# A change to a kernel

A Trainium2 kernel in raw Bass. Each change is traced through the code before it is run; then its result is given, and at the end why.

## The inputs

The reference program's inputs, by name, type and shape:

~~~text
x: float32 [128, 128, 64]
adj: float32 [128, 128, 128]
nodemask: float32 [128, 128]
L0_gnn_W1: float32 [128, 192]
L0_gnn_b1: float32 [192]
L0_gnn_W2: float32 [192, 64]
L0_gnn_b2: float32 [64]
L1_gnn_W0: float32 [64, 128]
L1_gnn_b0: float32 [128]
L1_gnn_W1: float32 [128, 128]
L1_gnn_b1: float32 [128]
L1_gnn_W2: float32 [128, 128]
L1_gnn_b2: float32 [128]
L1_gnn_Wout: float32 [128, 64]
L1_gnn_bout: float32 [64]
L2_gnn_weight: float32 [64, 64]
L2_gnn_bias: float32 [64]
L2_gnn_gamma: float32 [64]
L2_gnn_beta: float32 [64]
L3_gnn_t: float32 []
L3_gnn_W1: float32 [128, 64]
L3_gnn_b1: float32 [64]
L3_gnn_W2: float32 [64, 64]
L3_gnn_b2: float32 [64]
L3_gnn_E1: float32 [128, 64]
L3_gnn_be1: float32 [64]
L3_gnn_E2: float32 [64, 1]
L3_gnn_be2: float32 [1]
~~~

## The kernel

This version passes the check below. Parts that the changes do not touch are left out, as marked.

~~~python
import concourse.bass as bass
from concourse import mybir
from contextlib import ExitStack
F32 = mybir.dt.float32
F16 = mybir.dt.float16
I32 = mybir.dt.int32
ALU = mybir.AluOpType
ACT = mybir.ActivationFunctionType
AX = mybir.AxisListType
def gnn_stack_kernel(nc, a, out):
    B, N, F = a["x"].shape
    H = a["L0_gnn_W2"].shape[0]
# ... lines 13 to 28 left out
    XC = 512
    NXC = B * F // XC
    GX = XC // F
    ctx = ExitStack()
    with ctx:
        def sb(name, shape, dt=F32):
            return ctx.enter_context(nc.sbuf_tensor(name, shape, dt))
# ... lines 36 to 73 left out
        beta = sb("beta", [N, F])
# ... lines 75 to 85 left out
        var = sb("var", [N, B])
        dif = sb("dif", [N, B])
        msum = sb("msum", [N, B])
        std = sb("std", [N, B])
# ... lines 90 to 139 left out
        SLOT = (1, 2, 4, 5)
# ... lines 141 to 145 left out
        stat = acc[:, 2, GS * F:GS * F + 6 * F].rearrange("p (k f) -> p k f", f=F)
# ... lines 147 to 183 left out
        loads = [
# ... lines 185 to 190 left out
            (gamma[:, :], spread(a["L2_gnn_gamma"], F)), (beta[:, :], spread(a["L2_gnn_beta"], F)),
# ... lines 192 to 204 left out
        every = slice(0, B)
        halves = (slice(0, B // 2), slice(B // 2, B))
        most, last_ones = slice(0, 3 * B // 4), slice(3 * B // 4, B)
        def layernorm_std(act, n, cols=every):
            act.wait_ge(s_var64, n)
            nc.scalar.activation(std[:, cols], var[:, cols], ACT.Sqrt, bias=eps_col[:, 0:1], scale=1.0 / F)\
              .then_inc(s_std, 1)
        def layernorm_var(dve, n, cols=every):
            v = nc.vector
            m0, q0, m1, q1 = (bn6[:, cols, k] for k in (1, 2, 4, 5))
            v.tensor_tensor(msum[:, cols], m0, m1, ALU.add)
            v.tensor_tensor(dif[:, cols], m0, m1, ALU.subtract)
            v.tensor_tensor(var[:, cols], q0, q1, ALU.add).then_inc(s_lnstep, 1)
            dve.wait_ge(s_lnstep, 2 * n - 1)
            v.scalar_tensor_tensor(out=dif[:, cols], in0=dif[:, cols], scalar=F / 4.0, in1=dif[:, cols],
                                   op0=ALU.mult, op1=ALU.mult).then_inc(s_lnstep, 1)
            dve.wait_ge(s_lnstep, 2 * n)
            v.tensor_tensor(var[:, cols], var[:, cols], dif[:, cols], ALU.add).then_inc(s_var64, 1)
        def layernorm_rstd(dve, n, cols=every):
            v = nc.vector
            dve.wait_ge(s_std, n)
            v.reciprocal(rstd[:, cols], std[:, cols]).then_inc(s_rstd, 1)
            dve.wait_ge(s_rstd, n)
            v.scalar_tensor_tensor(out=nmr[:, cols], in0=msum[:, cols], scalar=-0.5, in1=rstd[:, cols],
                                   op0=ALU.mult, op1=ALU.mult).then_inc(s_ln, 1)
# ... lines 230 to 280 left out
        def unit(pair, first, count):
            return slots[:, pair * SU * SW:(pair + 1) * SU * SW].rearrange("p (t c) -> p t c", c=SW)[:, first:first + count, 0:H]
# ... lines 283 to 318 left out
        def pe_host_ranks(pe, g, p):
# ... lines 320 to 324 left out
            for q in range(GS):
                cols = slice(q * N, (q + 1) * N)
                nc.tensor.matmul(pA3[:, cols], rankT[:, cols], host[:, p, cols], start=False, stop=(q == GS - 1))
            for q in range(GS):
                cols = slice(q * N, (q + 1) * N)
                last = nc.tensor.matmul(pH[:, cols], host[:, p, cols], ident16[:, :], start=True, stop=True)
# ... lines 331 to 449 left out
        def act_rank(act, g, p, first, count):
            act.wait_ge(s_rank, g + 1)
            for t in range(first, first + count):
                last = nc.scalar.activation(rs[:, p, :, t, :], pA3[:, :].rearrange("p (q j) -> p q j", q=GS),
                                            ACT.Copy, bias=-float(t))
            if first + count == SC:
                last.then_inc(s_rs, 1)
        def act_rank_nodes(act, g):
            act.wait_ge(s_rkT, g + 1)
            act.wait_ge(s_first, g + 1)
            for q in range(GS):
                cols = slice(q * N, (q + 1) * N)
                last = nc.scalar.activation(rankT[:, cols], pA3[:, cols], ACT.Identity, bias=shift[:, q:q + 1])
# ... lines 463 to 510 left out
        def dve_rows(dve, g):
            v = nc.vector
            dve.wait_ge(s_dc, g + 1)
            v.scalar_tensor_tensor(out=over[:, :, :], in0=pSmall[:, 0:GS].unsqueeze(2).broadcast_to([N, GS, NC]),
                                   scalar=1.0 / SS, in1=cand[:, :].unsqueeze(1).broadcast_to([N, GS, NC]),
                                   op0=ALU.mult, op1=ALU.subtract).then_inc(s_nop, 1)
            v.tensor_scalar(degp[:, :], pSmall[:, 0:GS], float(SS - 1), None, ALU.add).then_inc(s_degp, 1)
            dve.wait_ge(s_nop, 9 * g + 1)
            v.tensor_scalar(rounded[:, :, :], over[:, :, :], 1.0 / SS, WHOLE, ALU.max, ALU.add).then_inc(s_nop, 1)
# ... lines 520 to 526 left out
        def dve_count_full(dve, g):
            v = nc.vector
            dve.wait_ge(s_nop, 9 * g + 3)
            v.tensor_reduce(nfull[:, :], over[:, :, :], AX.X, ALU.add).then_inc(s_nop, 1)
        def dve_own(dve, g):
            v = nc.vector
            dve.wait_ge(s_nop, 9 * g + 4)
            v.tensor_scalar(chunks[:, ds(g * GS, GS)], nfull[0:1, :], 1.0, None, ALU.add)
            v.tensor_scalar(own[:, :], nfull[:, :], float(SC), float(SC * MINC), ALU.mult, ALU.add).then_inc(s_nop, 1)
# ... lines 536 to 540 left out
        def dve_pieces(dve, g):
            v = nc.vector
            dve.wait_ge(s_nop, 9 * g + 6)
            v.tensor_scalar(least[:, :], left[:, :], float(SS - 1), -1.0, ALU.max, ALU.add).then_inc(s_nop, 1)
            dve.wait_ge(s_nop, 9 * g + 7)
            v.tensor_scalar(whole[:, :], least[:, :], 1.0 / SS, WHOLE, ALU.mult, ALU.add).then_inc(s_nop, 1)
            dve.wait_ge(s_nop, 9 * g + 8)
            v.tensor_scalar(pieces[:, :], whole[:, :], WHOLE, None, ALU.subtract).then_inc(s_pieces, 1)
        def dve_pads(dve, g, p):
            v = nc.vector
            dve.wait_ge(s_pieces, g + 1)
            v.scalar_tensor_tensor(out=pad[:, :], in0=pieces[:, :], scalar=-float(SS), in1=left[:, :],
                                   op0=ALU.mult, op1=ALU.add).then_inc(s_nop, 1)
        def dve_neg_pads(dve, g, p):
            v = nc.vector
            dve.wait_ge(s_nop, 9 * g + 9)
            v.tensor_scalar(neg_pad[:, p, :], pad[:, :], -float(SS - 1), 1.0 / SU, ALU.add, ALU.mult).then_inc(s_n, 1)
        def dve_first_rows(dve, g, p):
# ... lines 559 to 561 left out
            nc.vector.tensor_tensor(end[:, :], pSmall[:, 0:GS], pieces[:, :], ALU.add)
            nc.vector.scalar_tensor_tensor(out=shift[:, :], in0=pSmall[:, 0:GS], scalar=float(SS), in1=own[:, :],
                                           op0=ALU.mult, op1=ALU.subtract).then_inc(s_first, 1)
# ... lines 565 to 571 left out
        def dve_host_rows(dve, g, p):
            dve.wait_ge(s_from, g + 1)
            nc.vector.tensor_tensor(host[:, p, :], host[:, p, :], inside, ALU.mult).then_inc(s_host, 1)
# ... lines 575 to 587 left out
        def dve_half(k, q):
            sums = acc[:, q, :].rearrange("p (t h) -> p t h", t=SU)
            nc.vector.scalar_tensor_tensor(out=sums, in0=unit((q + k) % 2, 0, SU), scalar=0.0, in1=sums,
                                           op0=ALU.min, op1=ALU.add).then_inc(s_free[k], 1)
# ... lines 592 to 629 left out
        def dve_update(dve, b):
# ... lines 631 to 633 left out
            nc.vector.tensor_tensor(xb, pU, xb, ALU.add).then_inc(s_x0, 1)
# ... lines 635 to 641 left out
        def pool_sum(pool, b, g, q, total, first):
# ... lines 643 to 646 left out
            if not (known(b) and b == B - 1):
                pool.reg_add(first, total, 1)
                pool.wait_ge(s_D, first)
            else:
                pool.reg_add(first, total, B)
                pool.wait_ge(s_free[1], first)
            nc.gpsimd.tensor_tensor(acc[:, q, 0:2 * H], acc[:, q, 0:2 * H], acc[:, q, 2 * H:4 * H], ALU.add)
            shared = acc2[:, q % 2, :]
            nc.gpsimd.tensor_tensor(shared[:, 0:H], shared[:, 0:H], shared[:, H:2 * H], ALU.add).then_inc(s_half, 1)
            pool.wait_ge(s_half, b + 1)
            nc.gpsimd.tensor_tensor(hm2[:, q % 2, 0:H], shared[:, 0:H], shared[:, 2 * H:3 * H], ALU.add).then_inc(s_hm, 1)
        with nc.Block() as block:
# ... lines 659 to 730 left out
            def _(act):
# ... lines 732 to 734 left out
                nc.scalar.activation(std[:, 0:1], eps_col[:, 0:1], ACT.Sqrt)
# ... lines 736 to 786 left out
            def _(dve):
# ... lines 788 to 815 left out
                v.tensor_scalar(row_slots[0:1, :], row_i[0:1, :], -float(SS), None, ALU.mult)
                settled(v.tensor_scalar(cand[:, :], cand_i[:, :], float(SC) / SS, -1.0 / SS, ALU.mult, ALU.add))
# ... lines 818 to 827 left out
                settled(v.tensor_tensor(wac[0:F, 0:H], w1a[:, :], w1b[:, :], ALU.add))
                v.tensor_copy(wac[0:F, H:2 * H], w1b[:, :])
                settled(v.tensor_scalar(wac[:, 0:H], wac[:, 0:H], -1.0, None, ALU.mult))
# ... lines 831 to 839 left out
                settled(v.tensor_reduce(cnt_col[:, :], bank[1][:, 0:B], AX.X, ALU.add))
# ... lines 841 to 845 left out
                v.tensor_scalar(unscale[:, :], wexp[:, :], -(2.0 ** -8), None, ALU.mult)
                settled(v.reciprocal(wscale[:, :], wexp[:, :]))
                settled(v.tensor_scalar(wscale[:, :], wscale[:, :], 2.0 ** 8, None, ALU.mult))
                settled(v.tensor_scalar(wac[:, :], wac[:, :], wscale[0:F + 1, :], None, ALU.mult))
# ... lines 850 to 908 left out
            def _(pool):
# ... lines 910 to 937 left out
                first = pool.alloc_register("pool_next_difference")
# ... lines 939 to 941 left out
                def step(b, g, u, q, nxt, p, use):
                    if not (known(b) and b + 2 >= B):
                        pool_low(pool, b + 2, (q + 2) % GS)
                    pool_sum(pool, b, g, q, total, first)
# ... lines 946 to 970 left out
        with nc.Block() as block:
            @block.tensor
            def _(pe):
# ... lines 974 to 978 left out
                with pe.Fori(0, NI) as i:
                    for st in range(ST):
                        for u in range(2):
# ... lines 982 to 989 left out
                            for q in range(GS if st != 1 else 0):
                                cols = slice(q * N, (q + 1) * N)
                                if st == 0:
                                    last = nc.tensor.matmul(ps[0:F + 1, cols], h1[:, u, q, :],
                                                            adjT[:, ds((b0 + q) * N, N)], start=True, stop=True)
                                elif st in (3, 5):
                                    last = nc.tensor.matmul(ps[:, cols], msg[:, u, cols],
                                                            adjT[:, ds((b0 + q) * N, N)], start=True, stop=True)
                                elif st in (2, 4):
                                    w = l1w1 if st == 2 else l1w2
                                    last = nc.tensor.matmul(ps[:, cols], hid[:, u, cols], w[:, :], start=True, stop=True)
                                else:
                                    last = nc.tensor.matmul(ps[:, q * F:(q + 1) * F], hid[:, u, cols], l1wo[:, :],
# ... lines 1003 to 1030 left out
            def _(pool):
# ... lines 1032 to 1034 left out
                with pool.Fori(0, NI) as i:
                    for u in range(2):
                        pool.wait_ge(s_p1[u], ST * i + ST - 1)
                        adj_g = adjT[:, ds(grp(u, i) * GS * N, GS * N)].rearrange("p (q j) -> p q j", q=GS)
                        g.tensor_tensor(adj_g, adj_g, ident[:, :].unsqueeze(1).broadcast_to([N, GS, N]), ALU.add)
            @block.vector
            def _(dve):
# ... lines 1042 to 1047 left out
                def pair_stats(i, first, count):
                    for e in range(first, first + count):
                        last = stats(2 * GS * i + e)
                    return last
                def group_pair(i, before):
                    for st in (2, 4):
                        for u in range(2):
                            dve.wait_ge(s_p1[u], ST * i + st + 1)
                            bias = l1b1 if st == 2 else l1b2
                            nc.vector.tensor_tensor(
                                msg[:, u, :].rearrange("p (q d) -> p q d", q=GS),
                                l1_bank(u, st)[:, :].rearrange("p (q d) -> p q d", q=GS),
                                bias[:, :].unsqueeze(1).broadcast_to([N, GS, D1]), ALU.add).then_inc(s_c1[u], 1)
# ... lines 1061 to 1068 left out
                    for u in range(2):
                        dve.wait_ge(s_p1[u], ST * i + ST)
                        nc.vector.tensor_tensor(up3[u], l1_bank(u, ST - 1)[:, 0:GS * F].rearrange("p (q f) -> p q f", q=GS),
                                                l1bo[:, :].unsqueeze(1).broadcast_to([N, GS, F]), ALU.add)\
                          .then_inc(s_c1[u], 1)
                    for u in range(2):
                        dve.wait_ge(s_c1[u], ST * i + ST)
                        nc.vector.tensor_tensor(up3[u], up3[u],
                                                nm[:, ds(GS * grp(u, i), GS)].unsqueeze(2).broadcast_to([N, GS, F]),
                                                ALU.mult).then_inc(s_t1[u], 1)
                    for u in range(2):
                        xg = x[:, ds(GS * grp(u, i) * F, GS * F)]
                        dve.wait_ge(s_t1[u], 2 * i + 1)
                        nc.vector.tensor_tensor(xg, xg, upd[:, u, :], ALU.add).then_inc(s_t1[u], 1)
# ... lines 1083 to 1111 left out
        with nc.Block() as block:
            @block.tensor
            def _(pe):
                def neighbours(i, u):
                    pe.wait_ge(s_hn2[u], i + 1)
                    for q in range(GS):
                        odd = q % 2
                        first = (SLOT[q] - 1 + odd) * F
                        last = nc.tensor.matmul(bank[4 * u][:, (q // 2) * N:(q // 2 + 1) * N],
                                                hn[:, u, first:first + 2 * F],
# ... lines 1122 to 1144 left out
                    for q in range(GS):
                        norm_graph(s_hn2[u], u, GS * u, q, q == GS - 1)
                layernorm_std(act, 6, last_ones)
                act.wait_ge(s_ln, 6)
                with act.Fori(0, NI - 1) as i:
                    for u in range(2):
                        act.wait_ge(s_agg2[u], i + 1)
                        for q in range(GS):
                            norm_graph(s_hn2[u], u, GS * grp(u, i + 1), q, q == GS - 1)
            @block.vector
            def _(dve):
                v = nc.vector
                dve.wait_ge(s_bn1, NI)
                layernorm_var(dve, 6, last_ones)
                layernorm_rstd(dve, 6, last_ones)
                def copy_sums(i, u):
                    dve.wait_ge(s_agg2[u], i + 1)
                    v.tensor_copy(msg[:, u, 0:2 * N], bank[4 * u][:, 0:2 * N]).then_inc(s_aggs2[u], 1)
                def write_y(i, u):
                    b0 = GS * grp(u, i)
                    dve.wait_ge(s_lin2[u], i + 1)
                    v.tensor_tensor(y[:, ds(b0 * F, GS * F)].rearrange("p (q f) -> p q f", q=GS),
                                    bank[4 * u + 1][:, 0:GS * F].rearrange("p (q f) -> p q f", q=GS),
                                    l2b[:, :].unsqueeze(1).broadcast_to([N, GS, F]), ALU.add).then_inc(s_y2[u], 1)
                def stats_y(i, u):
                    b0 = GS * grp(u, i)
                    dve.wait_ge(s_y2[u], i + 1)
                    for q in range(GS):
                        last = v.bn_stats(bn6[:, ds(b0 + q, 1), :].rearrange("p a t -> p (a t)"),
                                          y[:, ds((b0 + q) * F, F)])
                    return last
                def pair(i):
                    for u in range(2):
                        ahead = following(i, u)
                        if ahead is not None:
                            copy_sums(*ahead)
                        before = preceding(i, u)
                        if before is not None:
                            stats_y(*before)
                        write_y(i, u)
                copy_sums(0, 0)
                pairs(dve, pair)
                stats_y(NI - 1, 1).then_inc(s_sq, 1)
                m0, q0, m1, q1 = (bn6[:, :, k] for k in (1, 2, 4, 5))
                dve.wait_ge(s_sq, 1)
                v.tensor_tensor(dif[:, :], m0, m0, ALU.mult)
                v.tensor_tensor(msum[:, :], m1, m1, ALU.mult)
                v.tensor_tensor(var[:, :], q0, q1, ALU.add).then_inc(s_sq, 1)
                dve.wait_ge(s_sq, 2)
                v.tensor_tensor(dif[:, :], dif[:, :], msum[:, :], ALU.add).then_inc(s_sq, 1)
                dve.wait_ge(s_sq, 3)
                v.scalar_tensor_tensor(out=ss[:, :], in0=dif[:, :], scalar=F / 2.0, in1=var[:, :],
                                       op0=ALU.mult, op1=ALU.add).then_inc(s_sq, 1)
        s_nrm = sem("row_norms_ready")
        s_y = [sem(f"y_chunk_normalised{k}") for k in range(2)]
        s_cutmask = sem("block_mask_step")
        s_ms = sem("y_masked_sums_made")
        s_blk = sem("own_blocks_cut")
        s_tot = sem("blocks_added_up")
        s_vb = sem("batchnorm_step")
        s_mean = sem("batchnorm_mean_ready")
        s_d = [sem(f"y_chunk_centred{k}") for k in range(2)]
        s_dq = sem("y_chunk_squared")
        s_dms = sem("y_square_chunk_summed")
        s_var = sem("batchnorm_std_ready")
        s_ya = sem("y_chunk_scaled")
        s_yb = sem("y_chunk_shifted")
        s_yc = sem("y_chunk_masked_relu")
        s_xn = sem("x_updated_layer2")
        s_bn2 = sem("layer3_stats_made")
        s_hn3 = [sem(f"l3_h_normalised{u}") for u in range(2)]
        s_agg3 = [sem(f"l3_neighbours_summed{u}") for u in range(2)]
        s_aggs3 = [sem(f"l3_neighbour_sums_copied{u}") for u in range(2)]
        s_lin3 = [sem(f"l3_hidden_made{u}") for u in range(2)]
        s_tanh = [sem(f"l3_tanh_made{u}") for u in range(2)]
        s_dh = [sem(f"l3_product_made{u}") for u in range(2)]
        s_xb = [sem(f"l3_x_with_bias_made{u}") for u in range(2)]
        s_new = [sem(f"l3_x_updated{u}") for u in range(2)]
        s_out = [sem(f"stored{u}") for u in range(2)]
        s_lnq = sem("l3_scales_step")
# ... lines 1225 to 1234 stand in the diff
        def xc(c):
            return x[:, ds(c * XC, XC)]
        def g3(ap):
            return ap.rearrange("p (g f) -> p g f", f=F)
        def per_graph(t, c):
# ... lines 1240 to 1250 stand in the diff
            v.tensor_tensor(xc(c), xc(c), yc(c), ALU.add).then_inc(s_xn, 1)
            dve.wait_ge(s_xn, c + 1)
# ... lines 1253 to 1265 stand in the diff
            dve.wait_ge(s_lnq, 6 * k + 1)
            v.tensor_scalar(var[:, cols], var[:, cols], 1.0 / F, EPS, ALU.mult, ALU.add)
            v.scalar_tensor_tensor(out=dif[:, cols], in0=dif[:, cols], scalar=0.25, in1=dif[:, cols],
                                   op0=ALU.mult, op1=ALU.mult).then_inc(s_lnq, 1)
            dve.wait_ge(s_lnq, 6 * k + 2)
# ... lines 1271 to 1277 stand in the diff
            dve.wait_ge(s_lnq, 6 * k + 4)
            v.tensor_tensor(error, error, var[:, cols], ALU.mult).then_inc(s_lnq, 1)
            dve.wait_ge(s_lnq, 6 * k + 5)
            v.scalar_tensor_tensor(out=rstd[:, cols], in0=error, scalar=1.5, in1=root, op0=ALU.add, op1=ALU.mult)             .then_inc(s_lnq, 1)
# ... lines 1282 to 1295 stand in the diff
                dve.wait_ge(s_agg3[u], i + 1)
                v.tensor_copy(msg[:, u, :], bank[4 * u][:, :]).then_inc(s_aggs3[u], 1)
            def update(i, u):
                if i > 0:
                    dve.wait_ge(s_out[u], 16 * i)
                v.tensor_tensor(upd[:, u, :].rearrange("p (q f) -> p q f", q=GS),
                                x[:, ds(GS * grp(u, i) * F, GS * F)].rearrange("p (q f) -> p q f", q=GS),
                                l3b2[:, :].unsqueeze(1).broadcast_to([N, GS, F]), ALU.add).then_inc(s_xb[u], 1)
                dve.wait_ge(s_dh[u], i + 1)
                dve.wait_ge(s_xb[u], i + 1)
# ... lines 1306 to 1318 stand in the diff
                if i > 0:
# ... lines 1320 to 1332 stand in the diff
                act.wait_ge(s_yb, c + 1)
                for b in range(c * GX + half * GX // 2, c * GX + (half + 1) * GX // 2):
                    yb = y[:, b * F:(b + 1) * F]
                    last = act.activation(yb, yb, ACT.Relu, scale=nm[:, b:b + 1])
                last.then_inc(s_yc, 1)
            def norm_group(i, u):
                if u == 0 and i % QC == 0:
                    act.wait_ge(s_ln3, i // QC + 1)
                for q in range(GS):
                    norm_graph(s_hn3[u], u, GS * grp(u, i), q, q == GS - 1)
            nc.scalar.activation(cnt_col[:, 0:1], eps_col[:, 0:1], ACT.Tanh)
            for c in range(LEAD - 1):
                masked_relu(c, 0)
                masked_relu(c, 1)
            norm_group(0, 0)
            norm_group(0, 1)
            masked_relu(LEAD - 1, 0)
            masked_relu(LEAD - 1, 1)
            for i in range(NI):
                for u in range(2):
                    if i + 1 < NI:
                        act.wait_ge(s_agg3[u], i + 1)
                        norm_group(i + 1, u)
                    act.wait_ge(s_lin3[u], i + 1)
                    nc.scalar.activation(hid[:, u, 0:2 * N], bank[4 * u + 1][:, 0:2 * N], ACT.Tanh,
                                         bias=l3b1[:, 0:1]).then_inc(s_tanh[u], 1)
                    if i + LEAD < NXC:
                        masked_relu(i + LEAD, u)
        def normalise(eng, ops, k):
            with eng.Fori(0, NXC // 2) as n:
                c = 2 * n + k
                ops.tensor_tensor(g3(yc(c)), g3(yc(c)), per_graph(ss, c), ALU.mult).then_inc(s_y[k], 1)
        def centre(eng, ops, k):
            with eng.Fori(0, NXC // 2) as n:
                c = 2 * n + k
                ops.tensor_tensor(g3(yc(c)), g3(yc(c)), per_feature(stat[:, 1, :]), ALU.subtract).then_inc(s_d[k], 1)
        with nc.Block() as block:
            @block.tensor
            def _(pe):
                for c in range(NXC):
                    pe.wait_ge(s_y[c % 2], c // 2 + 1)
                    last = nc.tensor.matmul(bank[0][0:GX, :], nm[:, c * GX:(c + 1) * GX], y[:, c * XC:(c + 1) * XC],
                                            start=(c == 0), stop=(c == NXC - 1))
                last.then_inc(s_ms, 1)
                pe.wait_ge(s_blk, 1)
                nc.tensor.matmul(bank[1][:, :], ones[0:GX, :], blk, start=True, stop=True).then_inc(s_tot, 1)
                for c in range(NXC):
                    pe.wait_ge(s_dq, c + 1)
                    nc.tensor.matmul(bank[2][0:GX, :], nm[:, c * GX:(c + 1) * GX], tmp[:, 2 + c % 2, :],
                                     start=(c == 0), stop=(c == NXC - 1)).then_inc(s_dms, 1)
                pe.wait_ge(s_blk, 2)
                nc.tensor.matmul(bank[3][:, :], ones[0:GX, :], blk, start=True, stop=True).then_inc(s_tot, 1)
                def neighbours(i, u):
                    pe.wait_ge(s_hn3[u], i + 1)
                    ps = bank[4 * u]
                    for q in range(GS):
                        odd = q % 2
                        first = (SLOT[q] - 1 + odd) * F
                        nc.tensor.matmul(ps[:, (q // 2) * N:(q // 2 + 1) * N], hn[:, u, first:first + 2 * F],
                                         adjT[:, ds((GS * grp(u, i) + q) * N, N)], start=(odd == 0), stop=(odd == 1))
                    for t in range(GS // 2):
                        first = SLOT[2 * t] * F
                        last = nc.tensor.transpose(ps[:, (2 + t) * N:(3 + t) * N], hn[:, u, first:first + 2 * F],
                                                   ident[:, :])
                    last.then_inc(s_agg3[u], 1)
                def hidden(i, u):
                    pe.wait_ge(s_aggs3[u], i + 1)
                    nc.tensor.matmul(bank[4 * u + 1][:, 0:2 * N], l3wb[:, :], msg[:, u, 0:2 * N], start=True, stop=False)
                    nc.tensor.matmul(bank[4 * u + 1][:, 0:2 * N], l3wa[:, :], msg[:, u, 2 * N:4 * N],
                                     start=False, stop=True).then_inc(s_lin3[u], 1)
                def product(i, u):
                    pe.wait_ge(s_tanh[u], i + 1)
                    if not (known(i) and i == 0):
                        pe.wait_ge(s_new[u], i)
                    for t in range(GS // 2):
                        last = nc.tensor.matmul(bank[4 * u + 2][:, t * 2 * F:(t + 1) * 2 * F],
                                                hid[:, u, t * N:(t + 1) * N], l3w2[:, :], start=True, stop=True)
                    last.then_inc(s_dh[u], 1)
                def pair(i):
                    for u in range(2):
                        ahead, behind = following(i, u), preceding(i, u)
                        if ahead is not None:
                            neighbours(*ahead)
                        hidden(i, u)
                        if behind is not None:
                            product(*behind)
                neighbours(0, 0)
                pairs(pe, pair)
                product(NI - 1, 1)
            @block.vector
            def _(dve):
                v = nc.vector
                steps = [0]
                def settled(ins):
                    steps[0] += 1
                    ins.then_inc(s_vb, 1)
                    dve.wait_ge(s_vb, steps[0])
                dve.wait_ge(s_nrm, 1)
                settled(v.tensor_scalar(ss[:, :], ss[:, :], 1e-12, None, ALU.max))
                settled(v.reciprocal(ss[:, :], ss[:, :]))
                normalise(dve, v, 0)
                dve.wait_ge(s_ms, 1)
                dve.wait_ge(s_cutmask, 3)
                v.tensor_tensor(blk, bank[0][0:GX, :], block_mask, ALU.mult).then_inc(s_blk, 1)
                dve.wait_ge(s_tot, 1)
                settled(v.tensor_reduce(stat[:, 0, :], bank[1][:, :].rearrange("p (g f) -> p f g", f=F), AX.X, ALU.add))
                v.tensor_scalar(stat[:, 1, :], stat[:, 0, :], rcnt[:, :], None, ALU.mult).then_inc(s_mean, 1)
                dve.wait_ge(s_mean, 1)
                centre(dve, v, 0)
                dve.wait_ge(s_dms, NXC)
                v.tensor_tensor(blk, bank[2][0:GX, :], block_mask, ALU.mult).then_inc(s_blk, 1)
                dve.wait_ge(s_tot, 2)
                settled(v.tensor_reduce(stat[:, 2, :], bank[3][:, :].rearrange("p (g f) -> p f g", f=F), AX.X, ALU.add))
                settled(v.tensor_scalar(stat[:, 3, :], stat[:, 2, :], rcnt[:, :], None, ALU.mult))
                dve.wait_ge(s_var, 1)
                settled(v.reciprocal(stat[:, 5, :], stat[:, 4, :]))
                settled(v.tensor_tensor(stat[:, 5, :], stat[:, 5, :], gamma[:, :], ALU.mult))
                fold_in(dve)
            @block.scalar
            def _(act):
                act.activation(ss[:, :], ss[:, :], ACT.Sqrt).then_inc(s_nrm, 1)
                for c in range(NXC):
                    act.wait_ge(s_d[c % 2], c // 2 + 1)
                    if c >= 2:
                        act.wait_ge(s_dms, c - 1)
                    act.activation(tmp[:, 2 + c % 2, :], yc(c), ACT.Square).then_inc(s_dq, 1)
                act.wait_ge(s_vb, 5)
                act.activation(stat[:, 4, :], stat[:, 3, :], ACT.Sqrt, bias=eps_col[:, 0:1]).then_inc(s_var, 1)
                fold_in_act(act)
            @block.gpsimd
            def _(pool):
                g = nc.gpsimd
                g.memset(block_mask, 1.0).then_inc(s_cutmask, 1)
                pool.wait_ge(s_cutmask, 1)
                g.affine_select(out=block_mask, in_=block_mask, compare_op=ALU.is_ge, fill=0.0,
                                base=0, pattern=[[1, XC]], channel_multiplier=-F).then_inc(s_cutmask, 1)
                pool.wait_ge(s_cutmask, 2)
                g.affine_select(out=block_mask, in_=block_mask, compare_op=ALU.is_ge, fill=0.0,
                                base=F - 1, pattern=[[-1, XC]], channel_multiplier=F).then_inc(s_cutmask, 1)
                pool.wait_ge(s_vb, 2)
# ... lines 1473 to 1479 stand in the diff
                    for u in range(2):
                        sp.wait_ge(s_new[u], i + 1)
                        sp.dma_start(out_v[:, ds(GS * grp(u, i), GS), :],
                                     upd[:, u, :].rearrange("p (q f) -> p q f", q=GS)).then_inc(s_out[u], 16)
                for u in range(2):
                    sp.wait_ge(s_out[u], 16 * NI)
_INS = ["x", "adj", "nodemask", "L0_gnn_W1", "L0_gnn_b1", "L0_gnn_W2", "L0_gnn_b2",
        "L1_gnn_W0", "L1_gnn_b0", "L1_gnn_W1", "L1_gnn_b1", "L1_gnn_W2", "L1_gnn_b2",
        "L1_gnn_Wout", "L1_gnn_bout", "L2_gnn_weight", "L2_gnn_bias", "L2_gnn_gamma",
        "L2_gnn_beta", "L3_gnn_W1", "L3_gnn_b1", "L3_gnn_W2", "L3_gnn_b2"]
_OUTS = [((128, 128, 64), "float32")]
def kernel(**inputs):
    import numpy as _np
    import concourse.bacc as _bacc
    from concourse import mybir as _mybir
    from concourse.bass_utils import run_bass_kernel_spmd as _run
    nc = _bacc.Bacc("TRN2", target_bir_lowering=False, num_devices=1)
    arrays, args = {}, {}
    for name in _INS:
        v = _np.ascontiguousarray(inputs[name])
        arrays[f"in_{name}_dram"] = v
        args[name] = nc.dram_tensor(f"in_{name}_dram", v.shape, _mybir.dt.from_np(v.dtype), kind="ExternalInput").ap()
    outs = [nc.dram_tensor(f"out_{i}_dram", s, _mybir.dt.from_np(_np.dtype(d)), kind="ExternalOutput").ap()
            for i, (s, d) in enumerate(_OUTS)]
    gnn_stack_kernel(nc, args, outs[0])
    r = _run(nc, [arrays], core_ids=[0])
    return r.results[0]["out_0_dram"]
~~~

## The check

Each version is built for the chip and then run in the instruction-level simulator with its race detector on. The run must end, and the outputs must be finite and agree with the reference within bounds. A version can fail by a data race, a semaphore race, a deadlock, NaN or inf, wrong values, a read of memory that it has not written, or a refusal by the build. The simulator fills memory that was never written with NaN and refuses most reads of bytes that still belong to an earlier tile.

## Change 1, to the kernel above

~~~diff
--- before.py
+++ after.py
@@ -1225,10 +1225,10 @@
         s_ln3 = sem("l3_scales_ready")
         s_minus = sem("minus_half_set")
         s_root = sem("inverse_root_estimated")
-        minus_half = sb("minus_half", [N, 4 * GX])
         LEAD = 6
-        QC = 4
-        QG = QC * GX
+        QC = 3
+        NB = (NXC + QC - 1) // QC
+        minus_half = sb("minus_half", [N, QC * GX])
         blk, block_mask = tmp[0:GX, 0, :], tmp[0:GX, 1, :]
         def yc(c):
             return y[:, ds(c * XC, XC)]
@@ -1240,11 +1240,11 @@
             return t[:, ds(c * GX, GX)].unsqueeze(2).broadcast_to([N, GX, F])
         def per_feature(t):
             return t.unsqueeze(1).broadcast_to([N, GX, F])
-        def scale_and_shift(dve, c):
-            v = nc.vector
-            v.tensor_tensor(g3(yc(c)), g3(yc(c)), per_feature(stat[:, 5, :]), ALU.mult).then_inc(s_ya, 1)
-            dve.wait_ge(s_ya, c + 1)
-            v.tensor_tensor(g3(yc(c)), g3(yc(c)), per_feature(beta[:, :]), ALU.add).then_inc(s_yb, 1)
+        def scale_chunk(c):
+            nc.vector.tensor_tensor(g3(yc(c)), g3(yc(c)), per_feature(stat[:, 5, :]), ALU.mult).then_inc(s_ya, 1)
+        def shift_chunk(pool, c):
+            pool.wait_ge(s_ya, c + 1)
+            nc.gpsimd.tensor_tensor(g3(yc(c)), g3(yc(c)), per_feature(beta[:, :]), ALU.add).then_inc(s_yb, 1)
         def add_to_x(dve, c):
             v = nc.vector
             dve.wait_ge(s_yc, 2 * c + 2)
@@ -1253,13 +1253,15 @@
             for e in range(GX):
                 last = stats(c * GX + e)
             last.then_inc(s_bn2, 1)
-            if c % QC == QC - 1:
+            if c % QC == QC - 1 or c == NXC - 1:
                 variances(dve, c // QC)
+        def batch(k):
+            return slice(k * QC * GX, min((k + 1) * QC, NXC) * GX)
         def variances(dve, k):
             v = nc.vector
-            cols = slice(k * QG, (k + 1) * QG)
+            cols = batch(k)
             m0, q0, m1, q1 = (bn6[:, cols, t] for t in (1, 2, 4, 5))
-            dve.wait_ge(s_bn2, QC * k + QC)
+            dve.wait_ge(s_bn2, min(QC * k + QC, NXC))
             v.tensor_tensor(msum[:, cols], m0, m1, ALU.add)
             v.tensor_tensor(var[:, cols], q0, q1, ALU.add)
             v.tensor_tensor(dif[:, cols], m0, m1, ALU.subtract).then_inc(s_lnq, 1)
@@ -1271,7 +1273,7 @@
             v.tensor_tensor(var[:, cols], var[:, cols], dif[:, cols], ALU.add).then_inc(s_lnq, 1)
         def scales(dve, k):
             v = nc.vector
-            cols = slice(k * QG, (k + 1) * QG)
+            cols = batch(k)
             root, error = std[:, cols], dif[:, cols]
             dve.wait_ge(s_root, k + 1)
             v.scalar_tensor_tensor(out=error, in0=root, scalar=-0.5, in1=root, op0=ALU.mult, op1=ALU.mult)             .then_inc(s_lnq, 1)
@@ -1282,14 +1284,24 @@
             dve.wait_ge(s_lnq, 6 * k + 6)
             v.scalar_tensor_tensor(out=nmr[:, cols], in0=msum[:, cols], scalar=-0.5, in1=rstd[:, cols],
                                    op0=ALU.mult, op1=ALU.mult).then_inc(s_ln3, 1)
-        def inverse_roots(pool):
+        def shifts_and_roots(pool):
             g = nc.gpsimd
+            def shifts(first, past):
+                for c in range(first, past):
+                    shift_chunk(pool, c)
+            def inverse_root(k):
+                cols = batch(k)
+                pool.wait_ge(s_lnq, 6 * k + 3)
+                g.tensor_tensor(std[:, cols], var[:, cols], minus_half[:, 0:cols.stop - cols.start], ALU.pow)\
+                 .then_inc(s_root, 1)
             g.memset(minus_half[:, :], -0.5).then_inc(s_minus, 1)
             pool.wait_ge(s_minus, 1)
-            for k in range(NXC // QC):
-                cols = slice(k * QG, (k + 1) * QG)
-                pool.wait_ge(s_lnq, 6 * k + 3)
-                g.tensor_tensor(std[:, cols], var[:, cols], minus_half[:, :], ALU.pow).then_inc(s_root, 1)
+            shifts(0, LEAD - 1)
+            inverse_root(0)
+            shifts(LEAD - 1, LEAD + 2)
+            for k in range(1, NB):
+                inverse_root(k)
+                shifts(min(QC * k + LEAD - 1, NXC), min(QC * k + QC + LEAD - 1, NXC))
         def fold_in(dve):
             v = nc.vector
             def copy_sums(i, u):
@@ -1306,13 +1318,12 @@
                 v.tensor_tensor(upd[:, u, :], bank[4 * u + 2][:, 0:GS * F], upd[:, u, :], ALU.add)\
                  .then_inc(s_new[u], 1)
             for c in range(3):
-                scale_and_shift(dve, c)
+                scale_chunk(c)
             for c in range(LEAD - 1):
                 add_to_x(dve, c)
-                if c + 3 <= LEAD:
-                    scale_and_shift(dve, c + 3)
-                if c == QC - 1:
-                    scales(dve, 0)
+                if c + 3 <= LEAD + 1:
+                    scale_chunk(c + 3)
+            scales(dve, 0)
             copy_sums(0, 0)
             for i in range(NI):
                 copy_sums(i, 1)
@@ -1320,13 +1331,13 @@
                     update(i - 1, 1)
                 if i + LEAD - 1 < NXC:
                     add_to_x(dve, i + LEAD - 1)
+                if (i + 2) % QC == 0 and (i + 2) // QC < NB:
+                    scales(dve, (i + 2) // QC)
                 if i + 1 < NI:
                     copy_sums(i + 1, 0)
                 update(i, 0)
-                if i + LEAD - 1 < NXC and (i + LEAD - 1) % QC == QC - 1:
-                    scales(dve, (i + LEAD - 1) // QC)
-                if i + LEAD + 1 < NXC:
-                    scale_and_shift(dve, i + LEAD + 1)
+                if i + LEAD + 2 < NXC:
+                    scale_chunk(i + LEAD + 2)
             update(NI - 1, 1)
         def fold_in_act(act):
             def masked_relu(c, half):
@@ -1473,7 +1484,7 @@
                 normalise(pool, g, 1)
                 pool.wait_ge(s_mean, 1)
                 centre(pool, g, 1)
-                inverse_roots(pool)
+                shifts_and_roots(pool)
             @block.sync
             def _(sp):
                 with sp.Fori(0, NI) as i:
~~~

### Trace

1. The diff, hunk by hunk.
- Constants: `QC` 4 to 3, `QG` removed, `NB` added, `minus_half` from 4*GX to QC*GX columns.
- `scale_and_shift` is split: `scale_chunk` on the vector engine (increments `s_ya`), `shift_chunk` on gpsimd (waits `s_ya`, increments `s_yb`).
- `add_to_x` also calls `variances` at `c == NXC - 1`; `batch(k)` is new; the `s_bn2` wait is clamped.
- `scales` uses `batch(k)`.
- `inverse_roots` becomes `shifts_and_roots`, which mixes shifts and `pow` on gpsimd.
- `fold_in` prologue: five adds, scales through chunk 7, then `scales(dve, 0)`.
- `fold_in` loop: `scales` moves to after `add_to_x`, keyed on `(i + 2) % QC`; `scale_chunk(i + LEAD + 2)`.
- gpsimd block: calls the new function.

2. Numbers. The output is (128, 128, 64), so B=128, N=128, F=64. XC=512, GX=8, NXC=128*64/512=16. With four graphs per group and two groups per trip, NI=16. `NB = (16 + 2) // 3` = 6. Batches cover chunks 0-2, 3-5, 6-8, 9-11, 12-14 and 15 alone. `batch(5)` is columns 120 to 128, within B.

3. Is `minus_half` large enough? It has 24 columns. Full batches use `0:24`, the last uses `0:8`. The memset covers all, and `pool.wait_ge(s_minus, 1)` precedes every `pow`. It is also 32 bytes per partition smaller, so space is no question.

4. Is the moved add legal on gpsimd? Its operands `y` and `beta` are both in SBUF; the Trainium skill bars gpsimd only from PSUM. The broadcast shape is the one `centre(pool, g, 1)` already uses on that engine. `beta` is among the `loads` of a much earlier block; the wait on that load is left out.

5. Is chunk c of `y` ordered through its three engines? The vector scale increments `s_ya`; gpsimd waits `c + 1`; its add increments `s_yb`; the scalar engine has `act.wait_ge(s_yb, c + 1)`; the relu halves increment `s_yc` twice; `add_to_x` waits `2 * c + 2`. Each semaphore has one incrementing engine and consecutive calls take c in order: scales 0,1,2,3,...,15 and shifts 0-4, 5-7, 8-10, 11-13, 14-15. The removed vector wait on `s_ya` is replaced by the gpsimd one. No unordered pair shows.

6. Does the prologue move? Scales 0-2 run; c=0..4 add chunks 0..4 and scale 3..7. `variances(0)` runs at c=2 and takes `s_lnq` to 3. Gpsimd shifts 0-4, then `inverse_root(0)` waits 3. `scales(dve, 0)` waits `s_root` 1, raises `s_lnq` to 6 and `s_ln3` to 1. The scalar engine's `norm_group(0, 0)` waits `s_ln3` 1 after relus 0-4, so it proceeds, and relu 5 follows the shift of chunk 5.

7. First loop trips. At i=0 `add_to_x(5)` calls `variances(1)`: increments 7, 8, 9 against waits 7 and 8. At i=1 `add_to_x(6)`, then (1+2)%3==0 gives `scales(1)`: `s_root` 2 comes after shifts 5-7, whose scales were issued in the prologue. It takes `s_lnq` to 12. The scalar engine's wait for batch 1 comes at group 3, which it prepares in its trip i=2, so `s_ln3` 2 is in time.

8. Middle trips. i=3: `add_to_x(8)`, `variances(2)` (to 15). i=4: `scales(2)` (to 18). i=6: `add_to_x(11)`, `variances(3)` (to 21). i=7: `scales(3)` (to 24). For gpsimd, root 2 follows shifts 8-10, whose scales were issued at i=0,1,2; root 3 follows 11-13, issued by i=5; shifts 14-15 follow root 3, with chunk 15 scaled at i=7. Relu 15 is in the scalar trip 9, before `add_to_x(15)` at vector trip 10. Nothing stalls here.

9. The counting of `s_lnq` relies on strict alternation: the waits `6 * k + 1` and `6 * k + 2` in `variances(k)` assume that all six increments of batch k-1 (three from its variances, three from its scales) are done. Does the short last batch keep that alternation? At i=9 `add_to_x(14)` has 14%3==2 and calls `variances(4)`: waits 25 and 26, ending at 27. (9+2)%3 is 2, so no `scales` runs in that trip.

10. Trip i=10 in order. `i + LEAD - 1` is 15, below 16, so `add_to_x(15)` runs first. The new condition `c == NXC - 1` calls `variances(dve, 5)`. The wait `min(18, 16)` on `s_bn2` is met at 16. The `dif` subtract increments `s_lnq` from 27 to 28. Then comes `dve.wait_ge(s_lnq, 6 * k + 1)` with k=5, which needs 31.

11. Can anything else supply increments 29 to 31? The incrementing lines of `s_lnq` are all in `variances` and `scales`, all vector-engine work. The missing three belong to `scales(4)`, which runs when `(i + 2) // QC` is 4, that is i=10, from the line after `add_to_x` in the same trip. It stands behind the blocked wait in the vector program. Gpsimd only waits on `s_lnq`: root 4 needs 27 and completes, root 5 needs 33 and blocks too.

12. Is i=10 really the trip of `scales(4)`? i+2 must be 12: 12%3 is 0 and 12//3 is 4, below NB=6. No earlier trip gives 4, so the vector engine stays at 28 against 31. The scalar engine blocks as well: preparing group 12 needs `s_ln3` 5, still 4.

13. Could something fail sooner? `scales(k)` reads `std` after `s_root` k+1 and `dif` and `var` after the `s_lnq` value that gpsimd waited for. Batches use disjoint columns. The gpsimd wait for 27 is met by the vector engine's own ordered third increment of batch 4, so no ambiguous wait arises. `copy_sums` and `update` keep their waits on `s_agg3` and `s_dh`. Nothing found precedes trip 10.

14. Forecast. The single-chunk last batch makes `variances(5)` run before `scales(4)`, and the vector engine then waits for 31 on a semaphore that only its own later instructions can raise past 28. This holds on every schedule, so a deadlock is expected; an unseen race earlier is the only rival.

Verdict before the run: it deadlocks (chance of passing: 2 in 100).

### Result

The version deadlocked.

~~~text
DeadlockException: Deadlock detected!
simulate(): machine quiescent with 35 timeline(s) still parked — deadlock:
  core 0 I-10306: parked on SemWait { wait: SyncWait { sync_type: semaphore, id: 212, ant_name: Some("l3_neighbour_sums_copied0"), wait_mode: sem_ge_reg, wait_value: None, wait_reg: Some("PE_tmp_10260") }, receive_overhead_ns: 29 }
  core 0 I-10872: parked on SemWait { wait: SyncWait { sync_type: semaphore, id: 226, ant_name: Some("l3_scales_step"), wait_mode: sem_ge_imm, wait_value: Some(31), wait_reg: None }, receive_overhead_ns: 7 }
[cut]
~~~

## Trying a fix

Steps 10 to 12 found it: I-10872, parked on `l3_scales_step` (`s_lnq`) for 31, is `variances(5)`, ahead of `scales(4)` in trip 10. I-10306 waits downstream for `copy_sums`; the rest is cut. A repair must put `scales(4)` before `add_to_x(15)`; swapping the two calls does so.

~~~diff
--- before.py
+++ after.py
@@ -1330,8 +1330,8 @@
                 if i > 0:
                     update(i - 1, 1)
+                if (i + 2) % QC == 0 and (i + 2) // QC < NB:
+                    scales(dve, (i + 2) // QC)
                 if i + LEAD - 1 < NXC:
                     add_to_x(dve, i + LEAD - 1)
-                if (i + 2) % QC == 0 and (i + 2) // QC < NB:
-                    scales(dve, (i + 2) // QC)
                 if i + 1 < NI:
                     copy_sums(i + 1, 0)
~~~

In trip 10 `scales(4)` takes `s_lnq` from 27 to 30, then `variances(5)` reaches 31 and ends at 33; `scales(5)` follows in trip 13. Root k follows shifts up to chunk 3k+4, whose scales were issued by trip 3k-4, before `scales(k)` in trip 3k-2, so no new cycle appears. No space or count changes. The remaining risk is a race that the deadlock hid. Chance of passing: 92 in 100.

The patched version passed the check.

The pass bears out the order and counts of the forecast in the simulator; the version was not run on a chip. The patch cures the fault. The batches, the gpsimd shifts and roots stay. It gives up the place of `add_to_x` before the wait on `s_root` in trips 1, 4 and 7 as well, though only trip 10 needed the swap. Nor must `scales(4)` come before `add_to_x(15)` in every repair, as was written before the run: the batches use disjoint columns, so separate semaphores for the steps of `variances` and of `scales` would also free `variances(5)`. The feared race did not appear. No other printed place needs mending.

## Why change 1 failed

The rule comes from the code: an engine must not wait for increments that only its own later instructions make. Before the change, batches of four divided 16, and each `scales` ran in the trip of its own `variances` (batch 0 in the prologue), ahead of the next batch. The change ran the `scales` of batches 1 to 4 one trip after their `variances`, and the short batch brought `variances(5)` into the trip of `scales(4)`, ahead of it.

A chip would hang as well (not run): the Trainium skill's hang page names an unsatisfiable semaphore wait as a cause.

The trace in hindsight. Steps 9 to 12 decided it, and their counts hold when recounted. Step 4 left the wait on the `beta` load open because its lines are left out; the patched version keeps the moved add and passed, which settles that for the check. Step 14's rival, an unseen earlier race, did not appear.

To carry over. Where two interleaved routines of one engine count one semaphore in strict alternation, check for every batch that the earlier batch's second routine still comes before the next batch's first in that engine's program. When a batch size does not divide the count, run the last short batch by hand, since its first routine comes sooner than the others.
